# A change to a kernel

A Trainium2 kernel in Tile for eight cores. Each change is traced through the code before it is run; then its result is given, and at the end why.

## The reference

~~~python
import numpy as np
import jax
import jax.numpy as jnp
def _softmax(x, axis=-1):
    return jax.nn.softmax(x, axis=axis)
def _gelu(x):
    return jax.nn.gelu(x, approximate=True)
def _silu(x):
    return jax.nn.silu(x)
def _sigmoid(x):
    return jax.nn.sigmoid(x)
def _layernorm(x, axis=-1, eps=1e-5):
    m = jnp.mean(x, axis=axis, keepdims=True)
    v = jnp.var(x, axis=axis, keepdims=True)
    return (x - m) / jnp.sqrt(v + eps)
def _scatter_add(tgt, idx, src, axis=0):
    return tgt.at[idx].add(src)
def _segment_sum(src, seg, n):
    return jax.ops.segment_sum(src, seg, n)
kernel_name = 'mk_conv_seq_d1_conv_nchw256_3f3193'
def setup_float32(seed: int = 0):
    np.random.seed(seed)
    _w = jnp.asarray
    def _rec_inputs():
        import jax
        import jax.numpy as jnp
        _gk = jax.random.key(0)
        x = -0.0002023 + 1 * jax.random.normal(jax.random.fold_in(_gk, 1), (32, 256, 28, 28), jnp.float32)
        return x
    x = _rec_inputs()
    def _L0_conv_setup():
        import jax, jax.numpy as jnp
        import numpy as np
        KH = KW = 9
        PAD = KH // 2
        NUM_LEVELS = 2
        ANG_LEVELS = 6
        FACBASE = 2
        NBINS = NUM_LEVELS * ANG_LEVELS
        BH, BW = (4, 3)
        EPS = 1e-05
        DN = ('NCHW', 'OIHW', 'NCHW')
        def _logpolar_masks():
            masks = np.zeros((NBINS, 1, KH, KW), np.float32)
            cy, cx = (KH // 2, KW // 2)
            two_pi = 2.0 * np.pi
            for i in range(KH):
                for j in range(KW):
                    dy, dx = (i - cy, j - cx)
                    r = np.hypot(dy, dx)
                    if r < 1.0:
                        continue
                    lev = int(np.floor(np.log(r) / np.log(FACBASE)))
                    lev = min(max(lev, 0), NUM_LEVELS - 1)
                    th = np.arctan2(dy, dx) % two_pi
                    ang = min(int(th / (two_pi / ANG_LEVELS)), ANG_LEVELS - 1)
                    masks[lev * ANG_LEVELS + ang, 0, i, j] = 1.0
            cnt = masks.sum(axis=(1, 2, 3), keepdims=True)
            return masks / np.maximum(cnt, 1.0)
        _MASKS = _logpolar_masks()
        def log_pooling(x):
            B, C, H, W = x.shape
            k = jnp.asarray(_MASKS, dtype=x.dtype)
            y = jax.lax.conv_general_dilated(x.reshape(B * C, 1, H, W), k, (1, 1), [(PAD, PAD), (PAD, PAD)], dimension_numbers=DN)
            y = y.reshape(B, C, BH, BW, H, W)
            y = y.transpose(0, 1, 4, 2, 5, 3)
            return y.reshape(B, C, BH * H, BW * W)
        key = jax.random.key(0)
        ks = jax.random.split(key, 4)
        B, C, H, W = (32, 256, 28, 28)
        return {'x': jax.random.normal(ks[0], (B, C, H, W), jnp.float32), 'w_conv1': jax.random.normal(ks[1], (C, C, BH, BW), jnp.float32) * 0.02, 'w_center': jax.random.normal(ks[2], (C, C, 1, 1), jnp.float32) * 0.05, 'b_center': jax.random.normal(ks[3], (C,), jnp.float32) * 0.01, 'gamma': jnp.ones((C,), jnp.float32), 'beta': jnp.zeros((C,), jnp.float32)}
    _L0_conv_all = _L0_conv_setup()
    _L0_conv_in = {k: v for k, v in _L0_conv_all.items() if k in ('w_conv1', 'w_center', 'b_center', 'gamma', 'beta', )}
    del _L0_conv_all
    return {
        "x": x,
        "L0_conv_w_conv1": _L0_conv_in["w_conv1"],
        "L0_conv_w_center": _L0_conv_in["w_center"],
        "L0_conv_b_center": _L0_conv_in["b_center"],
        "L0_conv_gamma": _L0_conv_in["gamma"],
        "L0_conv_beta": _L0_conv_in["beta"],
    }
def reference_float32(x, L0_conv_w_conv1, L0_conv_w_center, L0_conv_b_center, L0_conv_gamma, L0_conv_beta):
    import jax
    import jax.numpy as jnp
    def _L0_conv_ref(x, w_conv1, w_center, b_center, gamma, beta):
        import jax, jax.numpy as jnp
        import numpy as np
        KH = KW = 9
        PAD = KH // 2
        NUM_LEVELS = 2
        ANG_LEVELS = 6
        FACBASE = 2
        NBINS = NUM_LEVELS * ANG_LEVELS
        BH, BW = (4, 3)
        EPS = 1e-05
        DN = ('NCHW', 'OIHW', 'NCHW')
        def _logpolar_masks():
            masks = np.zeros((NBINS, 1, KH, KW), np.float32)
            cy, cx = (KH // 2, KW // 2)
            two_pi = 2.0 * np.pi
            for i in range(KH):
                for j in range(KW):
                    dy, dx = (i - cy, j - cx)
                    r = np.hypot(dy, dx)
                    if r < 1.0:
                        continue
                    lev = int(np.floor(np.log(r) / np.log(FACBASE)))
                    lev = min(max(lev, 0), NUM_LEVELS - 1)
                    th = np.arctan2(dy, dx) % two_pi
                    ang = min(int(th / (two_pi / ANG_LEVELS)), ANG_LEVELS - 1)
                    masks[lev * ANG_LEVELS + ang, 0, i, j] = 1.0
            cnt = masks.sum(axis=(1, 2, 3), keepdims=True)
            return masks / np.maximum(cnt, 1.0)
        _MASKS = _logpolar_masks()
        def log_pooling(x):
            B, C, H, W = x.shape
            k = jnp.asarray(_MASKS, dtype=x.dtype)
            y = jax.lax.conv_general_dilated(x.reshape(B * C, 1, H, W), k, (1, 1), [(PAD, PAD), (PAD, PAD)], dimension_numbers=DN)
            y = y.reshape(B, C, BH, BW, H, W)
            y = y.transpose(0, 1, 4, 2, 5, 3)
            return y.reshape(B, C, BH * H, BW * W)
        xp = log_pooling(x)
        out = jax.lax.conv_general_dilated(xp, w_conv1, (BH, BW), 'VALID', dimension_numbers=DN)
        out = out + jax.lax.conv_general_dilated(x, w_center, (1, 1), 'VALID', dimension_numbers=DN)
        out = out + b_center[None, :, None, None]
        mean = out.mean(axis=(0, 2, 3), keepdims=True)
        var = out.var(axis=(0, 2, 3), keepdims=True)
        out = (out - mean) * jax.lax.rsqrt(var + EPS)
        out = out * gamma[None, :, None, None] + beta[None, :, None, None]
        return jax.nn.relu(out + x)
    def _gn(v, G=32, eps=1e-5):
        B_, C_, H_, W_ = v.shape
        g = v.reshape(B_, G, C_ // G, H_, W_)
        m = jnp.mean(g, axis=(2, 3, 4), keepdims=True)
        s = jnp.var(g, axis=(2, 3, 4), keepdims=True)
        return ((g - m) / jnp.sqrt(s + eps)).reshape(v.shape)
    def _ln_c(v, eps=1e-6):
        m = jnp.mean(v, axis=1, keepdims=True)
        s = jnp.var(v, axis=1, keepdims=True)
        return (v - m) / jnp.sqrt(s + eps)
    def _ln_t(v, eps=1e-5):
        m = jnp.mean(v, axis=-1, keepdims=True)
        s = jnp.var(v, axis=-1, keepdims=True)
        return (v - m) / jnp.sqrt(s + eps)
    def _to_tokens(v):
        B_, C_, H_, W_ = v.shape
        return v.reshape(B_, C_, H_ * W_).transpose(0, 2, 1)
    def _from_tokens(t, like):
        B_, C_, H_, W_ = like.shape
        return t.transpose(0, 2, 1).reshape(B_, C_, H_, W_)
    x = _L0_conv_ref(x, L0_conv_w_conv1, L0_conv_w_center, L0_conv_b_center, L0_conv_gamma, L0_conv_beta)
    return x
_drawn_inputs = setup_float32
def setup_float32(seed=0):
    import zlib
    import numpy as np
    out = dict(_drawn_inputs(seed))
    spreads = {'L0_conv_gamma': (1.0, 0.2), 'L0_conv_beta': (0.0, 0.1)}
    factors = {}
    for name, (base, spread) in spreads.items():
        noise = np.random.default_rng([zlib.crc32(name.encode()), seed]).standard_normal(out[name].shape)
        drawn = base * np.exp(spread * noise) if base else spread * noise
        out[name] = jnp.asarray(drawn.astype(out[name].dtype))
    for name, factor in factors.items():
        out[name] = (out[name] * factor).astype(out[name].dtype)
    return out
def setup_inputs():
    return {k: jnp.asarray(v).astype(jnp.bfloat16) for k, v in setup_float32(0).items()}
def reference(**inputs):
    out = reference_float32(**{k: v.astype(jnp.float32) for k, v in inputs.items()})
    return jax.tree.map(lambda v: v.astype(jnp.bfloat16), out)
~~~

## The kernel

This version passes the check below.

~~~python
import ml_dtypes
import numpy as np
from concourse import mybir, bass
from concourse.libnrt import PhysicalAddress
from concourse.replica_groups import get_dma_mask_from_physical, logical_to_physical_core_id
BF = mybir.dt.bfloat16
F32 = mybir.dt.float32
ALU = mybir.AluOpType
ACTF = mybir.ActivationFunctionType
ENG = mybir.EngineType
EPS = 1e-5
NI = 4
HW = 784
def input_shard_spec():
    return {"x": (("core_a", "core_b", "hbm"), None, None, None)}
TAPS = [(-1, 1.0), (1, 1.0), (2, 1.0), (4, 1.0), (5, 1.0), (0, 1 / 2), (3, 1 / 2),
        (7, 1 / 11), (10, 1 / 11), (8, 1 / 11), (11, 1 / 11), (6, 1 / 14), (9, 1 / 14)]
VALID = [(0, 28, 0, 28), (0, 27, 0, 28), (0, 27, 1, 28), (1, 28, 0, 28), (1, 28, 0, 27),
         (0, 28, 0, 27), (0, 28, 1, 28),
         (0, 26, 0, 28), (2, 28, 0, 28), (0, 27, 2, 28), (1, 28, 0, 26), (0, 28, 0, 26), (0, 28, 2, 28)]
SHIFT = [(0, 0), (1, 0), (1, -1), (-1, 0), (-1, 1)]
WBATCH = [(0, 1), (1, 5), (5, 7), (7, 11), (11, 13)]
ORDER = [0, 1, 2, 3, 4, 5, 6, 7, 8, 9, 10, 11, 12]
GROUPS = [(0, 128, 1), (128, 64, 2), (192, 32, 4), (224, 32, 4)]
def kernel(tc, ins, outs):
    nc = tc.nc
    x = ins["x"].rearrange("i c h w -> c i (h w)")
    w1 = ins["L0_conv_w_conv1"]
    wc = ins["L0_conv_w_center"]
    out = outs[0].rearrange("i c h w -> i c (h w)")
    ident_np = np.eye(128, dtype=np.float32)
    sel_np = np.zeros((128, 3, 128), np.float32)
    p = np.arange(128)
    for k, (m, wgt) in enumerate([(128, 1 / 8), (64, 1 / 16), (32, 1 / 32)]):
        sel_np[:, k, :] = ((p[:, None] % m) == (p[None, :] % m)) * wgt
    ident_d = nc.inline_tensor(ident_np.astype(ml_dtypes.bfloat16))
    sel_d = nc.inline_tensor(sel_np.reshape(128, 384))
    with (
        tc.sbuf_pool(name="sb", bufs=1) as pool,
        tc.sbuf_pool(name="rot", bufs=2) as rot,
        tc.psum_pool(name="ps", bufs=1) as pp,
        tc.tile_pool(name="dr", bufs=1, space=bass.MemoryType.DRAM) as dpool,
    ):
        xc = [pool.tile([128, 2, HW], BF, name=f"xc{i}") for i in range(NI)]
        v2 = [pool.tile([128, 2, 29, 28], BF, name=f"v2_{i}") for i in range(NI)]
        S = [[pool.tile([128, 2, VALID[t][1] - VALID[t][0], VALID[t][3] - VALID[t][2]], BF, name=f"s{t}_{i}")
              for i in range(NI)] for t in (7, 9, 11)]
        b32 = [pool.tile([128, 2, 33, 32], BF, name=f"b32_{i}") for i in range(NI)]
        b33 = [pool.tile([128, 2, 30, 32], BF, name=f"b33_{i}") for i in range(NI)]
        b34 = [pool.tile([128, 2, 31, 32], BF, name=f"b34_{i}") for i in range(NI)]
        h2s = [pool.tile([128, 2, 36, 32], BF, name=f"h2_{k}") for k in range(2)]
        h5s = [pool.tile([128, 2, 36, 32], BF, name=f"h5_{k}") for k in range(2)]
        h3 = pool.tile([128, 2, 36, 32], BF, name="h3")
        wraw = [[pool.tile([128, 128, 12], BF, name=f"wraw{ct}", tag=f"wraw{ct}") for ct in range(2)] for o in range(2)]
        wcr = pool.tile([128, 2, 256], BF, name="wcr")
        wt = [[pool.tile([128, 2 * (b - a), 128], BF, name=f"wt{o}_{a}") for (a, b) in WBATCH] for o in range(2)]
        ident = pool.tile([128, 128], BF, name="ident")
        sel = pool.tile([128, 3, 128], F32, name="sel")
        warm = pool.tile([128, 512], BF, name="warm")
        ones8 = pool.tile([8, 1], F32, name="ones8")
        eps_t = pool.tile([128, 1], F32, name="eps_t")
        convA = pool.tile([128, NI, HW], BF, name="convA")
        prm = pool.tile([3, 256], BF, name="prm")
        prmx = pool.tile([3, 4, 128], BF, name="prmx")
        par = pool.tile([128, 4, 3], F32, name="par")
        ys = [pool.tile([128, n, HW], BF, name=f"y{g}") for g, n in enumerate((4, 2, 1, 1))]
        res = [None] + [pool.tile([128, n, HW], BF, name=f"res{g}") for g, n in ((1, 2), (2, 1), (3, 1))]
        rs = [pool.tile([8, 256], F32, name=f"rs{g}") for g in range(4)]
        recv = [dpool.tile([8, 128, 4 // GROUPS[g][2], HW], BF, name=f"recv{g}") for g in range(4)]
        def load_x(eng, i):
            eng.dma_start(out=xc[i][:], in_=x[:, i, :].rearrange("(k p) f -> p k f", p=128))
        nc.sync.dma_start(out=ident[:], in_=nc_const(nc, ident_d))
        load_x(nc.sync, 0)
        nc.scalar.dma_start(out=wcr[:], in_=wc.rearrange("(o p) c h w -> p o (c h w)", p=128))
        w1r = w1.rearrange("o c h w -> o c (h w)")
        for ct in range(2):
            nc.sync.dma_start(out=wraw[0][ct][:], in_=w1r[0:128, ct * 128:ct * 128 + 128, :])
        for i in range(1, NI):
            load_x(nc.sync, i)
        for i in (2, 3):
            nc.sync.dma_start(out=v2[i][:, :, 0:28, :].rearrange("p k r c -> p k (r c)"),
                              in_=x[:, i, :].rearrange("(k p) f -> p k f", p=128))
        for ct in range(2):
            nc.sync.dma_start(out=wraw[1][ct][:], in_=w1r[128:256, ct * 128:ct * 128 + 128, :])
        for k, nm in enumerate(("gamma", "beta", "b_center")):
            nc.sync.dma_start(out=prm[k:k + 1, :], in_=ins["L0_conv_" + nm].rearrange("(a c) -> a c", a=1))
        nc.sync.dma_start(out=sel[:].rearrange("p a b -> p (a b)"), in_=nc_const(nc, sel_d))
        for pr in range(2):
            nc.sync.dma_start(out=res[1][:, pr, :], in_=ins["x"][2 * pr:2 * pr + 2, 128:192].rearrange("i c h w -> i c (h w)"))
        for g in (2, 3):
            c0 = GROUPS[g][0]
            nc.sync.dma_start(out=res[g][:, 0, :], in_=ins["x"][:, c0:c0 + 32].rearrange("i c h w -> i c (h w)"))
        nc.vector.memset(warm[:], 0.0)
        nc.vector.memset(ones8[:], 1.0)
        nc.vector.memset(eps_t[:], EPS)
        for k in range(2):
            nc.vector.memset(h2s[k][:], 0.0)
        nc.vector.memset(h3[:, :, 3:4, 0:30], 0.0)
        nc.vector.memset(h3[:, :, 32:34, 0:30], 0.0)
        def borders(i):
            if i < 2:
                nc.gpsimd.memset(h5s[i][:, :, 2:4, :], 0.0)
                nc.gpsimd.memset(h5s[i][:, :, 32:34, :], 0.0)
                nc.gpsimd.memset(h5s[i][:, :, 4:32, 28:32], 0.0)
            nc.gpsimd.memset(b32[i][:, :, 0:2, :], 0.0)
            nc.gpsimd.memset(b32[i][:, :, 31:33, :], 0.0)
            nc.gpsimd.memset(b32[i][:, :, 2:31, 30:32], 0.0)
            nc.gpsimd.memset(b33[i][:, :, :, 30:32], 0.0)
            nc.gpsimd.memset(b34[i][:, :, :, 30:32], 0.0)
        def prep_weights(o):
            for bi, (a, b) in enumerate(WBATCH):
                pt = pp.tile([128, 1024], BF, name="wps", tag="conv", bufs=7)
                n = 0
                for t in range(a, b):
                    for ct in range(2):
                        bn = TAPS[t][0]
                        src = wcr[:, o, ct * 128:ct * 128 + 128] if bn < 0 else wraw[o][ct][:, :, bn]
                        nc.tensor.transpose(pt[:, n * 128:n * 128 + 128], src, ident[:])
                        n += 1
                nc.scalar.activation(wt[o][bi][:].rearrange("p a b -> p (a b)"), pt[:, 0:n * 128], ACTF.Copy, scale=TAPS[a][1])
        def wblk(o, t, ct, c0, n):
            for bi, (a, b) in enumerate(WBATCH):
                if a <= t < b:
                    return wt[o][bi][:, 2 * (t - a) + ct, c0:c0 + n]
        def add(o_, a_, b_):
            nc.vector.tensor_tensor(o_, a_, b_, ALU.add)
        def rows(t):
            return t.rearrange("p k (r c) -> p k r c", c=28)
        def flat(t, a, n):
            return t.rearrange("p k r c -> p k (r c)")[:, :, a:a + n]
        def pair_rows(i):
            src = rows(xc[i][:])
            if i < 2:
                nc.gpsimd.tensor_tensor(v2[i][:, :, 1:28, :], src[:, :, 0:27, :], src[:, :, 1:28, :], ALU.add)
                nc.gpsimd.tensor_copy(v2[i][:, :, 0:29:28, :], src[:, :, 0:28:27, :])
            else:
                nc.gpsimd.dma_start(out=flat(v2[i][:], 28, 756), in_=xc[i][:, :, 0:756], accum_op=ALU.add)
                nc.gpsimd.tensor_copy(v2[i][:, :, 28, :], src[:, :, 27, :])
        def edges(i):
            nc.scalar.activation(h2s[i % 2][:, :, 4:32, 1:30:28], rows(xc[i][:])[:, :, :, 0:28:27], ACTF.Copy)
        def pool_image(i):
            X = rows(xc[i][:])
            h2, h5 = h2s[i % 2], h5s[i % 2]
            B2, B3, B4 = b32[i], b33[i], b34[i]
            add(h2[:, :, 4:32, 2:29], X[:, :, :, 0:27], X[:, :, :, 1:28])
            add(h3[:, :, 4:32, 0:28], h2[:, :, 4:32, 0:28], X)
            nc.vector.tensor_copy(h3[:, :, 4:32, 28:30], h2[:, :, 4:32, 28:30])
            add(h5[:, :, 4:32, 0:28], h2[:, :, 4:32, 0:28], h3[:, :, 4:32, 2:30])
            add(B2[:, :, 2:31, 0:30], h3[:, :, 3:32, 0:30], h3[:, :, 4:33, 0:30])
            nc.gpsimd.tensor_tensor(S[0][i][:], B2[:, :, 5:31, 1:29], h5[:, :, 8:34, 0:28], ALU.add)
            add(B3[:, :, :, 0:30], B2[:, :, 1:31, 0:30], h3[:, :, 4:34, 0:30])
            add(B4[:, :, :, 0:30], B2[:, :, 0:31, 0:30], B2[:, :, 2:33, 0:30])
            add(S[1][i][:], B3[:, :, 3:30, 0:26], h2[:, :, 8:35, 0:26])
            add(S[2][i][:], B4[:, :, 3:31, 4:30], h2[:, :, 8:36, 5:31])
            nc.gpsimd.dma_start(out=flat(B2[:], 2 * 32 + 1, 25 * 32 + 28), in_=flat(h5[:], 2 * 32, 25 * 32 + 28), accum_op=ALU.add)
            nc.gpsimd.dma_start(out=flat(B3[:], 4, 26 * 32 + 26), in_=flat(h2[:], 32 + 5, 26 * 32 + 26), accum_op=ALU.add)
            nc.gpsimd.dma_start(out=flat(B4[:], 0, 27 * 32 + 26), in_=flat(h2[:], 0, 27 * 32 + 26), accum_op=ALU.add)
        def moving(t, ct, i, r0, r1):
            a, b, c0, c1 = VALID[t]
            if t < 5:
                dy, dx = SHIFT[t]
                return xc[i][:, ct].rearrange("p (r c) -> p r c", c=28)[:, r0 + dy:r1 + dy, c0 + dx:c1 + dx]
            if t == 5:
                return v2[i][:, ct, r0 + 1:r1 + 1, c0 + 1:c1 + 1]
            if t == 6:
                return v2[i][:, ct, r0:r1, c0 - 1:c1 - 1]
            if t == 8:
                return b32[i][:, ct, r0 - a + 2:r1 - a + 2, 1:29]
            if t == 10:
                return b33[i][:, ct, r0 - a:r1 - a, 4:30]
            if t == 12:
                return b34[i][:, ct, r0 - a:r1 - a, 0:26]
            return S[(t - 7) // 2][i][:, ct, r0 - a:r1 - a, :]
        def new_tile():
            return pp.tile([128, 512], F32, name="cps", tag="conv", bufs=7)
        def conv_taps(ps, g, imgs, h, taps):
            c0, n, par_imgs = GROUPS[g]
            for t in taps:
                a, b, x0, x1 = VALID[t]
                r0, r1 = max(a, 14 * h), min(b, 14 * h + 14)
                for ct in range(2):
                    for j, i in enumerate(imgs):
                        o_ = ps[j * n:(j + 1) * n, 0:392].rearrange("p (r c) -> p r c", c=28)[:, r0 - 14 * h:r1 - 14 * h, x0:x1]
                        kw = {} if n == 128 else dict(tile_position=(0, j * n))
                        nc.tensor.matmul(o_, lhsT=wblk(c0 // 128, t, ct, c0 % 128, n), rhs=moving(t, ct, i, r0, r1),
                                         start=(t == 0 and ct == 0), stop=(t == ORDER[-1] and ct == 1), **kw)
        groups = [list(range(8))]
        with tc.manual_schedule(engines={ENG.PE, ENG.DVE, ENG.Activation, ENG.Pool}), tc.collective(replica_groups=groups, shared_outs=[r[:] for r in rs] + [r[:] for r in recv], sems=8) as cc:
            def send_stats(g, st):
                mv = pool.tile([128, 2], F32, name=f"mv{g}")
                nc.vector.bn_aggr(mv[:], st[:].rearrange("p a b -> p (a b)"))
                nc.vector.scalar_tensor_tensor(mv[:, 1:2], mv[:, 0:1], mv[:, 0:1], mv[:, 1:2], ALU.mult, ALU.add)
                pr = pp.tile([128, 512], F32, name="sps", tag="stat", bufs=1)
                k = min(g, 2)
                for q in range(2):
                    nc.tensor.matmul(pr[0:1, q * 128:q * 128 + 128], lhsT=mv[:, q:q + 1], rhs=sel[:, k, :], start=True, stop=True)
                row = pool.tile([1, 256], F32, name=f"row{g}")
                nc.scalar.activation(row[:], pr[0:1, 0:256], ACTF.Copy)
                inc = cc.remote_dma_broadcast_einops(rs[g][:], row[:], remote_sem=cc.sems[g], repeat="R p f -> S (R p) f")
                cc.wait_inc(cc.sems[g], inc, acquire=[rs[g][:]])
            def coefficients(g):
                pt = pp.tile([128, 512], F32, name="sps2", tag="stat", bufs=1)
                for q in range(2):
                    nc.tensor.matmul(pt[:, q:q + 1], lhsT=rs[g][:, q * 128:q * 128 + 128], rhs=ones8[:], start=True, stop=True)
                tot = pool.tile([128, 8], F32, name=f"tot{g}")
                nc.vector.tensor_copy(tot[:, 0:2], pt[:, 0:2])
                m, e2, nv, sd, a, nm, sh = (tot[:, q:q + 1] for q in range(7))
                nc.vector.scalar_tensor_tensor(nv, m, m, e2, ALU.mult, ALU.subtract)
                nc.vector.tensor_scalar(nv, nv, 0.0, -1.0, ALU.min, ALU.mult)
                nc.scalar.activation(sd, nv, ACTF.Sqrt, bias=eps_t[:])
                nc.vector.tensor_tensor(nm, m, par[:, g, 2:3], ALU.add)
                nc.vector.tensor_tensor(nm, par[:, g, 2:3], nm, ALU.subtract)
                nc.vector.reciprocal(sd, sd)
                nc.vector.tensor_tensor(a, sd, par[:, g, 0:1], ALU.mult)
                nc.vector.scalar_tensor_tensor(sh, nm, a, par[:, g, 1:2], ALU.mult, ALU.add)
                return a, sh
            def epilogue(g, a, sh, k, src, resid):
                z = rot.tile([128, 392], F32, name="z", bufs=3)
                nc.vector.scalar_tensor_tensor(z[:], src, a, resid, ALU.mult, ALU.add)
                dst = ys[g][:].rearrange("p i f -> p (i f)")[:, k * 392:(k + 1) * 392]
                nc.scalar.activation(dst, z[:], ACTF.Relu, bias=sh)
            def deliver(g):
                c0, n, par_imgs = GROUPS[g]
                nj = 4 // par_imgs
                for arm in tc.SwitchCoreId([ENG.Pool, ENG.SP], n=128):
                    r = arm.logical % 8
                    if r == 0:
                        cc.wait_entry_barrier(synchronizes=[])
                        if par_imgs == 1:
                            nc.sync.dma_start(out=out[0:4, c0:c0 + n, :].rearrange("i c f -> c i f"), in_=ys[g][:])
                        else:
                            for q in range(nj):
                                nc.sync.dma_start(out=out[par_imgs * q:par_imgs * (q + 1), c0:c0 + n, :], in_=ys[g][:, q, :])
                        tot = 0
                        for s in range(1, 8):
                            sp = arm.logical + s
                            m = get_dma_mask_from_physical(logical_to_physical_core_id(sp), arm.pa.phys)
                            tot += bin(m).count("1")
                        cc.wait_inc(cc.sems[4 + g], tot, acquire=[recv[g][:]])
                        for q in range(nj):
                            for i in range(par_imgs):
                                k = q * par_imgs + i
                                nc.sync.dma_start(
                                    out=out[4 + k:32:4, c0:c0 + n, :].rearrange("s c f -> c s f"),
                                    in_=recv[g][1:8, i * n:(i + 1) * n, q, :].rearrange("s c f -> c s f"))
                    else:
                        dst = PhysicalAddress.from_phys(logical_to_physical_core_id(arm.logical - r))
                        m = get_dma_mask_from_physical(arm.pa.phys, dst.phys)
                        o_ = recv[g][r]
                        cc.remote_dma(o_, ys[g][:], remote_sem=cc.sems[4 + g], pid=dst.pnc, routing_id=dst.rid, dma_engine_mask=m)
            wps = pp.tile([128, 512], F32, name="wps0", tag="stat", bufs=1)
            for _ in range(10):
                nc.tensor.matmul(wps[:], lhsT=warm[:, 0:128], rhs=warm[:], start=True, stop=True)
            act0 = pool.tile([1, 1], F32, name="act0")
            nc.scalar.activation(act0[:], eps_t[0:1, :], ACTF.Sqrt)
            borders(0)
            pair_rows(0)
            edges(0)
            prep_weights(0)
            edges(1)
            pair_rows(1)
            pool_image(0)
            pair_rows(2)
            pair_rows(3)
            borders(1)
            L0, L1 = ORDER[:7], ORDER[7:]
            A = {}
            for i, h in ((0, 0), (0, 1), (1, 0), (1, 1)):
                A[i, h] = new_tile()
                conv_taps(A[i, h], 0, [i], h, L0)
            prep_weights(1)
            for i, h in ((2, 0), (2, 1), (3, 0)):
                A[i, h] = new_tile()
                conv_taps(A[i, h], 0, [i], h, L0)
            pool_image(1)
            borders(2)
            edges(2)
            pool_image(2)
            borders(3)
            for g, (c0, n, reps) in enumerate(GROUPS):
                for j in range(reps):
                    nc.scalar.activation(prmx[:, g, j * n:(j + 1) * n], prm[:, c0:c0 + n], ACTF.Copy)
            ppar = pp.tile([128, 512], F32, name="ppar", tag="stat", bufs=1)
            for g in range(4):
                nc.tensor.matmul(ppar[:, 3 * g:3 * g + 3], lhsT=prmx[:, g, :], rhs=ident[0:3, 0:3], start=True, stop=True)
            nc.scalar.activation(par[:].rearrange("p a b -> p (a b)"), ppar[:, 0:12], ACTF.Copy)
            def finish_A(i, h):
                conv_taps(A[i, h], 0, [i], h, L1)
                nc.scalar.activation(convA[:, i, 392 * h:392 * h + 392], A[i, h][:, 0:392], ACTF.Copy)
            finish_A(0, 0)
            finish_A(0, 1)
            A[3, 1] = new_tile()
            conv_taps(A[3, 1], 0, [3], 1, L0)
            finish_A(1, 0)
            finish_A(1, 1)
            edges(3)
            pool_image(3)
            stA = pool.tile([128, 8, 6], F32, name="stA")
            for i in (2, 3):
                for h in range(2):
                    finish_A(i, h)
            for i in range(NI):
                for h in range(2):
                    nc.vector.bn_stats(stA[:, 2 * i + h, :], convA[:, i, 392 * h:392 * h + 392])
            def close(g):
                a, sh = coefficients(g)
                for k, src in enumerate(srcs[g]):
                    if g == 0:
                        i, h = k // 2, k % 2
                        resid = xc[i][:, 0, 392 * h:392 * h + 392]
                    else:
                        resid = res[g][:].rearrange("p i f -> p (i f)")[:, k * 392:(k + 1) * 392]
                    epilogue(g, a, sh, k, src, resid)
                deliver(g)
            srcs = {0: [convA[:, i, 392 * h:392 * h + 392] for i in range(NI) for h in range(2)]}
            stats = {0: stA}
            for g in range(1, 4):
                c0, n, par_imgs = GROUPS[g]
                nj = 4 // par_imgs
                srcs[g] = []
                stats[g] = pool.tile([128, 2 * nj, 6], F32, name=f"st{g}")
                for k in range(2 * nj):
                    q, h = k // 2, k % 2
                    imgs = list(range(q * par_imgs, (q + 1) * par_imgs))
                    ps = new_tile()
                    if k == 0:
                        conv_taps(ps, g, imgs, h, ORDER[:4])
                        send_stats(g - 1, stats[g - 1])
                        conv_taps(ps, g, imgs, h, ORDER[4:])
                    elif k == 1:
                        conv_taps(ps, g, imgs, h, ORDER[:8])
                        close(g - 1)
                        conv_taps(ps, g, imgs, h, ORDER[8:])
                    else:
                        conv_taps(ps, g, imgs, h, ORDER)
                    nc.vector.bn_stats(stats[g][:, k, :], ps[:, 0:392])
                    srcs[g].append(ps[:, 0:392])
            send_stats(3, stats[3])
            close(3)
def nc_const(nc, t):
    return t[:, :]
~~~

## The check

Each version is built for the chip and then run in the instruction-level simulator with its race detector on. The run must end, and the outputs must be finite and agree with the reference within bounds. A version can fail by a data race, a semaphore race, a deadlock, NaN or inf, wrong values, a read of memory that it has not written, or a refusal by the build. The simulator fills memory that was never written with NaN and refuses most reads of bytes that still belong to an earlier tile. Tile gives a tile its slot at its first write; tiles of one tag take their slots in the order in which the code first writes them, while other ready work may be reordered; a deadlock over slots is found when the kernel is built. The race detector takes semaphore waits and drains, with what follows from them, as order. Queue order serves between TensorE's matmuls and transposes, except in the row-tile case below; on another engine it does not order a compute instruction's write after an earlier compute instruction's read, whatever the distance. It also counts as data races, when nothing orders them, two engines on one PSUM bank and 32-partition quadrant, reads included; two matmuls from different row tiles of one tiling mode into one bank and quadrant; and two Pool instructions in which different Q7 cores both read or both write the same 16 partitions, the cores being counted from each operand's start partition. A wait on an engine's compute instruction covers its earlier compute instructions. Most reads of SBUF or PSUM bytes last written under another tensor's name are refused, padding included.

## Change 1, to the kernel above

~~~diff
--- before.py
+++ after.py
@@ -8,6 +8,7 @@
 ALU = mybir.AluOpType
 ACTF = mybir.ActivationFunctionType
 ENG = mybir.EngineType
+AXX = mybir.AxisListType.X
 EPS = 1e-5
 NI = 4
 HW = 784
@@ -48,25 +49,44 @@
         b32 = [pool.tile([128, 2, 33, 32], BF, name=f"b32_{i}") for i in range(NI)]
         b33 = [pool.tile([128, 2, 30, 32], BF, name=f"b33_{i}") for i in range(NI)]
         b34 = [pool.tile([128, 2, 31, 32], BF, name=f"b34_{i}") for i in range(NI)]
-        h2s = [pool.tile([128, 2, 36, 32], BF, name=f"h2_{k}") for k in range(2)]
-        h5s = [pool.tile([128, 2, 36, 32], BF, name=f"h5_{k}") for k in range(2)]
-        h3 = pool.tile([128, 2, 36, 32], BF, name="h3")
-        wraw = [[pool.tile([128, 128, 12], BF, name=f"wraw{ct}", tag=f"wraw{ct}") for ct in range(2)] for o in range(2)]
-        wcr = pool.tile([128, 2, 256], BF, name="wcr")
-        wt = [[pool.tile([128, 2 * (b - a), 128], BF, name=f"wt{o}_{a}") for (a, b) in WBATCH] for o in range(2)]
+        arena = pool.tile([128, 18944], BF, name="arena")
+        used = [0]
+        def carve(*shape):
+            n = int(np.prod(shape))
+            v = arena[:, used[0]:used[0] + n]
+            used[0] += n
+            if len(shape) == 3:
+                v = v.rearrange("p (a b c) -> p a b c", a=shape[0], b=shape[1])
+            elif len(shape) == 2:
+                v = v.rearrange("p (a b) -> p a b", a=shape[0])
+            return v
+        h2s = [carve(2, 36, 32) for k in range(2)]
+        h5s = [carve(2, 36, 32) for k in range(2)]
+        h3 = carve(2, 36, 32)
+        wr = [carve(128, 12) for ct in range(2)]
+        wraw = [wr, wr]
+        wcr = carve(2, 256)
+        wt = [[carve(2 * (b - a), 128) for (a, b) in WBATCH],
+              [pool.tile([128, 2 * (b - a), 128], BF, name=f"wt1_{a}")[:] for (a, b) in WBATCH]]
+        warm = carve(512)
+        rxA = arena[:, 0:7 * 2 * HW].rearrange("p (s i f) -> p s i f", s=7, i=2)
+        rxD = arena[:, 7 * 2 * HW:7 * 2 * HW + 8 * HW].rearrange("p (s f) -> p s f", s=8)
+        resD = pool.tile([128, 8, HW], BF, name="resD")
+        mvD = pool.tile([128, 8, 2], F32, name="mvD")
         ident = pool.tile([128, 128], BF, name="ident")
         sel = pool.tile([128, 3, 128], F32, name="sel")
-        warm = pool.tile([128, 512], BF, name="warm")
         ones8 = pool.tile([8, 1], F32, name="ones8")
-        eps_t = pool.tile([128, 1], F32, name="eps_t")
+        zero_t = pool.tile([128, 1], F32, name="zero_t")
         convA = pool.tile([128, NI, HW], BF, name="convA")
         prm = pool.tile([3, 256], BF, name="prm")
         prmx = pool.tile([3, 4, 128], BF, name="prmx")
         par = pool.tile([128, 4, 3], F32, name="par")
-        ys = [pool.tile([128, n, HW], BF, name=f"y{g}") for g, n in enumerate((4, 2, 1, 1))]
-        res = [None] + [pool.tile([128, n, HW], BF, name=f"res{g}") for g, n in ((1, 2), (2, 1), (3, 1))]
-        rs = [pool.tile([8, 256], F32, name=f"rs{g}") for g in range(4)]
-        recv = [dpool.tile([8, 128, 4 // GROUPS[g][2], HW], BF, name=f"recv{g}") for g in range(4)]
+        ys = [convA, pool.tile([128, 2, HW], BF, name="y1"), pool.tile([128, 1, HW], BF, name="y2")]
+        res = [None, pool.tile([128, 2, HW], BF, name="res1"), pool.tile([128, 1, HW], BF, name="res2"), resD]
+        rs = [pool.tile([8, 256], F32, name=f"rs{g}") for g in range(3)]
+        recvA = dpool.tile([8, 128, 2, HW], BF, name="recvA")
+        recv = [None] + [dpool.tile([8, 128, 4 // GROUPS[g][2], HW], BF, name=f"recv{g}") for g in (1, 2)]
+        fence = dpool.tile([1, 2], F32, name="fence")
         def load_x(eng, i):
             eng.dma_start(out=xc[i][:], in_=x[:, i, :].rearrange("(k p) f -> p k f", p=128))
         nc.sync.dma_start(out=ident[:], in_=nc_const(nc, ident_d))
@@ -74,14 +94,14 @@
         nc.scalar.dma_start(out=wcr[:], in_=wc.rearrange("(o p) c h w -> p o (c h w)", p=128))
         w1r = w1.rearrange("o c h w -> o c (h w)")
         for ct in range(2):
-            nc.sync.dma_start(out=wraw[0][ct][:], in_=w1r[0:128, ct * 128:ct * 128 + 128, :])
+            nc.sync.dma_start(out=wraw[0][ct], in_=w1r[0:128, ct * 128:ct * 128 + 128, :])
         for i in range(1, NI):
             load_x(nc.sync, i)
         for i in (2, 3):
             nc.sync.dma_start(out=v2[i][:, :, 0:28, :].rearrange("p k r c -> p k (r c)"),
                               in_=x[:, i, :].rearrange("(k p) f -> p k f", p=128))
         for ct in range(2):
-            nc.sync.dma_start(out=wraw[1][ct][:], in_=w1r[128:256, ct * 128:ct * 128 + 128, :])
+            nc.sync.dma_start(out=wraw[1][ct], in_=w1r[128:256, ct * 128:ct * 128 + 128, :])
         for k, nm in enumerate(("gamma", "beta", "b_center")):
             nc.sync.dma_start(out=prm[k:k + 1, :], in_=ins["L0_conv_" + nm].rearrange("(a c) -> a c", a=1))
         nc.sync.dma_start(out=sel[:].rearrange("p a b -> p (a b)"), in_=nc_const(nc, sel_d))
@@ -90,11 +110,11 @@
         for g in (2, 3):
             c0 = GROUPS[g][0]
             nc.sync.dma_start(out=res[g][:, 0, :], in_=ins["x"][:, c0:c0 + 32].rearrange("i c h w -> i c (h w)"))
-        nc.vector.memset(warm[:], 0.0)
+        nc.vector.memset(warm, 0.0)
         nc.vector.memset(ones8[:], 1.0)
-        nc.vector.memset(eps_t[:], EPS)
+        nc.vector.memset(zero_t[:], 0.0)
         for k in range(2):
-            nc.vector.memset(h2s[k][:], 0.0)
+            nc.vector.memset(h2s[k], 0.0)
         nc.vector.memset(h3[:, :, 3:4, 0:30], 0.0)
         nc.vector.memset(h3[:, :, 32:34, 0:30], 0.0)
         def borders(i):
@@ -117,7 +137,7 @@
                         src = wcr[:, o, ct * 128:ct * 128 + 128] if bn < 0 else wraw[o][ct][:, :, bn]
                         nc.tensor.transpose(pt[:, n * 128:n * 128 + 128], src, ident[:])
                         n += 1
-                nc.scalar.activation(wt[o][bi][:].rearrange("p a b -> p (a b)"), pt[:, 0:n * 128], ACTF.Copy, scale=TAPS[a][1])
+                nc.scalar.activation(wt[o][bi].rearrange("p a b -> p (a b)"), pt[:, 0:n * 128], ACTF.Copy, scale=TAPS[a][1])
         def wblk(o, t, ct, c0, n):
             for bi, (a, b) in enumerate(WBATCH):
                 if a <= t < b:
@@ -152,9 +172,9 @@
             add(B4[:, :, :, 0:30], B2[:, :, 0:31, 0:30], B2[:, :, 2:33, 0:30])
             add(S[1][i][:], B3[:, :, 3:30, 0:26], h2[:, :, 8:35, 0:26])
             add(S[2][i][:], B4[:, :, 3:31, 4:30], h2[:, :, 8:36, 5:31])
-            nc.gpsimd.dma_start(out=flat(B2[:], 2 * 32 + 1, 25 * 32 + 28), in_=flat(h5[:], 2 * 32, 25 * 32 + 28), accum_op=ALU.add)
-            nc.gpsimd.dma_start(out=flat(B3[:], 4, 26 * 32 + 26), in_=flat(h2[:], 32 + 5, 26 * 32 + 26), accum_op=ALU.add)
-            nc.gpsimd.dma_start(out=flat(B4[:], 0, 27 * 32 + 26), in_=flat(h2[:], 0, 27 * 32 + 26), accum_op=ALU.add)
+            nc.gpsimd.dma_start(out=flat(B2[:], 2 * 32 + 1, 25 * 32 + 28), in_=flat(h5, 2 * 32, 25 * 32 + 28), accum_op=ALU.add)
+            nc.gpsimd.dma_start(out=flat(B3[:], 4, 26 * 32 + 26), in_=flat(h2, 32 + 5, 26 * 32 + 26), accum_op=ALU.add)
+            nc.gpsimd.dma_start(out=flat(B4[:], 0, 27 * 32 + 26), in_=flat(h2, 0, 27 * 32 + 26), accum_op=ALU.add)
         def moving(t, ct, i, r0, r1):
             a, b, c0, c1 = VALID[t]
             if t < 5:
@@ -185,40 +205,81 @@
                         nc.tensor.matmul(o_, lhsT=wblk(c0 // 128, t, ct, c0 % 128, n), rhs=moving(t, ct, i, r0, r1),
                                          start=(t == 0 and ct == 0), stop=(t == ORDER[-1] and ct == 1), **kw)
         groups = [list(range(8))]
-        with tc.manual_schedule(engines={ENG.PE, ENG.DVE, ENG.Activation, ENG.Pool}), tc.collective(replica_groups=groups, shared_outs=[r[:] for r in rs] + [r[:] for r in recv], sems=8) as cc:
+        with tc.manual_schedule(engines={ENG.PE, ENG.DVE, ENG.Activation, ENG.Pool, ENG.SP}), tc.collective(
+                replica_groups=groups, sems=10,
+                shared_outs=[r[:] for r in rs] + [rxA, rxD, resD[:], mvD[:], recvA[:], recv[1][:], recv[2][:]]) as cc:
+            sem_stats, sem_A, sem_data = cc.sems[0:3], cc.sems[3:5], {1: cc.sems[5], 2: cc.sems[6]}
+            sem_res, sem_mvD, sem_rawD = cc.sems[7:10]
+            def to_rank0(arm, dst, src, sem):
+                r = arm.logical % 8
+                home = PhysicalAddress.from_phys(logical_to_physical_core_id(arm.logical - r))
+                m = get_dma_mask_from_physical(arm.pa.phys, home.phys)
+                cc.remote_dma(dst, src, remote_sem=sem, pid=home.pnc, routing_id=home.rid, dma_engine_mask=m)
+            def arrivals(arm, sem, times, acquire):
+                tot = 0
+                for r in range(1, 8):
+                    m = get_dma_mask_from_physical(logical_to_physical_core_id(arm.logical + r), arm.pa.phys)
+                    tot += bin(m).count("1")
+                cc.wait_inc(sem, times * tot, acquire=acquire)
+            def moments(mv, st):
+                nc.vector.bn_aggr(mv, st[:].rearrange("p a b -> p (a b)"))
+                nc.vector.scalar_tensor_tensor(mv[:, 1:2], mv[:, 0:1], mv[:, 0:1], mv[:, 1:2], ALU.mult, ALU.add)
             def send_stats(g, st):
                 mv = pool.tile([128, 2], F32, name=f"mv{g}")
-                nc.vector.bn_aggr(mv[:], st[:].rearrange("p a b -> p (a b)"))
-                nc.vector.scalar_tensor_tensor(mv[:, 1:2], mv[:, 0:1], mv[:, 0:1], mv[:, 1:2], ALU.mult, ALU.add)
+                moments(mv[:], st)
                 pr = pp.tile([128, 512], F32, name="sps", tag="stat", bufs=1)
                 k = min(g, 2)
                 for q in range(2):
                     nc.tensor.matmul(pr[0:1, q * 128:q * 128 + 128], lhsT=mv[:, q:q + 1], rhs=sel[:, k, :], start=True, stop=True)
                 row = pool.tile([1, 256], F32, name=f"row{g}")
                 nc.scalar.activation(row[:], pr[0:1, 0:256], ACTF.Copy)
-                inc = cc.remote_dma_broadcast_einops(rs[g][:], row[:], remote_sem=cc.sems[g], repeat="R p f -> S (R p) f")
-                cc.wait_inc(cc.sems[g], inc, acquire=[rs[g][:]])
-            def coefficients(g):
+                inc = cc.remote_dma_broadcast_einops(rs[g][:], row[:], remote_sem=sem_stats[g], repeat="R p f -> S (R p) f")
+                cc.wait_inc(sem_stats[g], inc, acquire=[rs[g][:]])
+                return row
+            def coefficients(g, pt):
+                tot = pool.tile([128, 8], F32, name=f"tot{g}")
+                nc.vector.tensor_copy(tot[:, 0:2], pt[:, 0:2])
+                m, e2, var, a, nm, sh = (tot[:, q:q + 1] for q in range(6))
+                gamma, beta, bias = (par[:, g, q:q + 1] for q in range(3))
+                nc.vector.scalar_tensor_tensor(var, m, m, e2, ALU.mult, ALU.subtract, reverse1=True)
+                nc.vector.scalar_tensor_tensor(nm, m, bias, bias, ALU.add, ALU.subtract, reverse1=True)
+                nc.vector.tensor_scalar(var, var, 0.0, EPS, ALU.max, ALU.add)
+                nc.scalar.activation(var, var, ACTF.Sqrt)
+                nc.vector.reciprocal(var, var)
+                nc.vector.tensor_tensor(a, var, gamma, ALU.mult)
+                nc.vector.scalar_tensor_tensor(sh, nm, a, beta, ALU.mult, ALU.add)
+                return a, sh
+            def totals(g):
                 pt = pp.tile([128, 512], F32, name="sps2", tag="stat", bufs=1)
                 for q in range(2):
                     nc.tensor.matmul(pt[:, q:q + 1], lhsT=rs[g][:, q * 128:q * 128 + 128], rhs=ones8[:], start=True, stop=True)
-                tot = pool.tile([128, 8], F32, name=f"tot{g}")
-                nc.vector.tensor_copy(tot[:, 0:2], pt[:, 0:2])
-                m, e2, nv, sd, a, nm, sh = (tot[:, q:q + 1] for q in range(7))
-                nc.vector.scalar_tensor_tensor(nv, m, m, e2, ALU.mult, ALU.subtract)
-                nc.vector.tensor_scalar(nv, nv, 0.0, -1.0, ALU.min, ALU.mult)
-                nc.scalar.activation(sd, nv, ACTF.Sqrt, bias=eps_t[:])
-                nc.vector.tensor_tensor(nm, m, par[:, g, 2:3], ALU.add)
-                nc.vector.tensor_tensor(nm, par[:, g, 2:3], nm, ALU.subtract)
-                nc.vector.reciprocal(sd, sd)
-                nc.vector.tensor_tensor(a, sd, par[:, g, 0:1], ALU.mult)
-                nc.vector.scalar_tensor_tensor(sh, nm, a, par[:, g, 1:2], ALU.mult, ALU.add)
-                return a, sh
+                return pt
             def epilogue(g, a, sh, k, src, resid):
                 z = rot.tile([128, 392], F32, name="z", bufs=3)
                 nc.vector.scalar_tensor_tensor(z[:], src, a, resid, ALU.mult, ALU.add)
                 dst = ys[g][:].rearrange("p i f -> p (i f)")[:, k * 392:(k + 1) * 392]
                 nc.scalar.activation(dst, z[:], ACTF.Relu, bias=sh)
+            def deliver_A(h):
+                for arm in tc.SwitchCoreId([ENG.Pool, ENG.SP], n=128):
+                    r = arm.logical % 8
+                    if r == 0:
+                        cc.wait_entry_barrier(synchronizes=[])
+                        nc.sync.dma_start(out=out[2 * h:2 * h + 2, 0:128, :].rearrange("i c f -> c i f"),
+                                          in_=convA[:, 2 * h:2 * h + 2, :])
+                        arrivals(arm, sem_A[h], 1, [recvA[:]] if h else [rxA])
+                        if h == 0:
+                            out_A(0)
+                    else:
+                        to_rank0(arm, recvA[r] if h else rxA[:, r - 1], convA[:, 2 * h:2 * h + 2, :], sem_A[h])
+            def out_A(h):
+                for s in range(1, 8):
+                    nc.sync.dma_start(out=out[4 * s + 2 * h:4 * s + 2 * h + 2, 0:128, :].rearrange("i c f -> c i f"),
+                                      in_=recvA[s] if h else rxA[:, s - 1])
+            def out_A_rest(row):
+                for arm in tc.SwitchCoreId([ENG.SP], n=128):
+                    if arm.logical % 8 == 0:
+                        nc.sync.dma_start(out=fence[:], in_=row[:, 0:2])
+                        out_A(1)
             def deliver(g):
                 c0, n, par_imgs = GROUPS[g]
                 nj = 4 // par_imgs
@@ -226,17 +287,9 @@
                     r = arm.logical % 8
                     if r == 0:
                         cc.wait_entry_barrier(synchronizes=[])
-                        if par_imgs == 1:
-                            nc.sync.dma_start(out=out[0:4, c0:c0 + n, :].rearrange("i c f -> c i f"), in_=ys[g][:])
-                        else:
-                            for q in range(nj):
-                                nc.sync.dma_start(out=out[par_imgs * q:par_imgs * (q + 1), c0:c0 + n, :], in_=ys[g][:, q, :])
-                        tot = 0
-                        for s in range(1, 8):
-                            sp = arm.logical + s
-                            m = get_dma_mask_from_physical(logical_to_physical_core_id(sp), arm.pa.phys)
-                            tot += bin(m).count("1")
-                        cc.wait_inc(cc.sems[4 + g], tot, acquire=[recv[g][:]])
+                        for q in range(nj):
+                            nc.sync.dma_start(out=out[par_imgs * q:par_imgs * (q + 1), c0:c0 + n, :], in_=ys[g][:, q, :])
+                        arrivals(arm, sem_data[g], 1, [recv[g][:]])
                         for q in range(nj):
                             for i in range(par_imgs):
                                 k = q * par_imgs + i
@@ -244,15 +297,37 @@
                                     out=out[4 + k:32:4, c0:c0 + n, :].rearrange("s c f -> c s f"),
                                     in_=recv[g][1:8, i * n:(i + 1) * n, q, :].rearrange("s c f -> c s f"))
                     else:
-                        dst = PhysicalAddress.from_phys(logical_to_physical_core_id(arm.logical - r))
-                        m = get_dma_mask_from_physical(arm.pa.phys, dst.phys)
-                        o_ = recv[g][r]
-                        cc.remote_dma(o_, ys[g][:], remote_sem=cc.sems[4 + g], pid=dst.pnc, routing_id=dst.rid, dma_engine_mask=m)
+                        to_rank0(arm, recv[g][r], ys[g][:], sem_data[g])
+            def send_to_rank0(*sends):
+                for arm in tc.SwitchCoreId([ENG.Pool], n=128):
+                    r = arm.logical % 8
+                    if r:
+                        for dst, src, sem in sends:
+                            to_rank0(arm, dst(r), src, sem)
+            def finish_D(srcs):
+                c0, n, par_imgs = GROUPS[3]
+                tot = pool.tile([128, 2], F32, name="totD")
+                pt = pp.tile([128, 512], F32, name="sps3", tag="stat", bufs=1)
+                z = [xc[k][:].rearrange("p k f -> p (k f)").bitcast(F32) for k in range(4)]
+                for arm in tc.SwitchCoreId([ENG.Pool, ENG.SP, ENG.DVE, ENG.Activation, ENG.PE], n=128):
+                    if arm.logical % 8:
+                        continue
+                    cc.wait_entry_barrier(synchronizes=[])
+                    arrivals(arm, sem_res, 1, [resD[:, 1:8, :]])
+                    arrivals(arm, sem_mvD, 1, [mvD[:, 1:8, :]])
+                    arrivals(arm, sem_rawD, 2, [rxD[:, 1:8, :]])
+                    nc.vector.tensor_reduce(tot[:], mvD[:].rearrange("p r q -> p q r"), AXX, ALU.add)
+                    nc.tensor.matmul(pt[:, 0:2], lhsT=sel[:, 2, :], rhs=tot[:], start=True, stop=True)
+                    a, sh = coefficients(3, pt)
+                    for s in range(8):
+                        nc.vector.scalar_tensor_tensor(z[s % 4], rxD[:, s, :], a, resD[:, s, :], ALU.mult, ALU.add)
+                        nc.scalar.activation(rxD[:, s, :], z[s % 4], ACTF.Relu, bias=sh)
+                        nc.sync.dma_start(out=out[4 * s:4 * s + 4, c0:c0 + n, :], in_=rxD[:, s, :])
             wps = pp.tile([128, 512], F32, name="wps0", tag="stat", bufs=1)
             for _ in range(10):
-                nc.tensor.matmul(wps[:], lhsT=warm[:, 0:128], rhs=warm[:], start=True, stop=True)
+                nc.tensor.matmul(wps[:], lhsT=warm[:, 0:128], rhs=warm, start=True, stop=True)
             act0 = pool.tile([1, 1], F32, name="act0")
-            nc.scalar.activation(act0[:], eps_t[0:1, :], ACTF.Sqrt)
+            nc.scalar.activation(act0[:], zero_t[0:1, :], ACTF.Sqrt)
             borders(0)
             pair_rows(0)
             edges(0)
@@ -277,6 +352,8 @@
             edges(2)
             pool_image(2)
             borders(3)
+            edges(3)
+            pool_image(3)
             for g, (c0, n, reps) in enumerate(GROUPS):
                 for j in range(reps):
                     nc.scalar.activation(prmx[:, g, j * n:(j + 1) * n], prm[:, c0:c0 + n], ACTF.Copy)
@@ -293,8 +370,7 @@
             conv_taps(A[3, 1], 0, [3], 1, L0)
             finish_A(1, 0)
             finish_A(1, 1)
-            edges(3)
-            pool_image(3)
+            send_to_rank0((lambda r: resD[:, r, :], resD[:, 0, :], sem_res))
             stA = pool.tile([128, 8, 6], F32, name="stA")
             for i in (2, 3):
                 for h in range(2):
@@ -303,7 +379,7 @@
                 for h in range(2):
                     nc.vector.bn_stats(stA[:, 2 * i + h, :], convA[:, i, 392 * h:392 * h + 392])
             def close(g):
-                a, sh = coefficients(g)
+                a, sh = coefficients(g, totals(g))
                 for k, src in enumerate(srcs[g]):
                     if g == 0:
                         i, h = k // 2, k % 2
@@ -311,7 +387,10 @@
                     else:
                         resid = res[g][:].rearrange("p i f -> p (i f)")[:, k * 392:(k + 1) * 392]
                     epilogue(g, a, sh, k, src, resid)
-                deliver(g)
+                    if g == 0 and k % 4 == 3:
+                        deliver_A(k // 4)
+                if g:
+                    deliver(g)
             srcs = {0: [convA[:, i, 392 * h:392 * h + 392] for i in range(NI) for h in range(2)]}
             stats = {0: stA}
             for g in range(1, 4):
@@ -325,7 +404,9 @@
                     ps = new_tile()
                     if k == 0:
                         conv_taps(ps, g, imgs, h, ORDER[:4])
-                        send_stats(g - 1, stats[g - 1])
+                        row = send_stats(g - 1, stats[g - 1])
+                        if g == 2:
+                            out_A_rest(row)
                         conv_taps(ps, g, imgs, h, ORDER[4:])
                     elif k == 1:
                         conv_taps(ps, g, imgs, h, ORDER[:8])
@@ -335,7 +416,13 @@
                         conv_taps(ps, g, imgs, h, ORDER)
                     nc.vector.bn_stats(stats[g][:, k, :], ps[:, 0:392])
                     srcs[g].append(ps[:, 0:392])
-            send_stats(3, stats[3])
-            close(3)
+                    if g == 3:
+                        if k == 1:
+                            moments(mvD[:, 0, :], stats[3])
+                            send_to_rank0((lambda r: mvD[:, r, :], mvD[:, 0, :], sem_mvD))
+                        piece = slice(392 * k, 392 * k + 392)
+                        nc.scalar.activation(rxD[:, 0, piece], ps[:, 0:392], ACTF.Copy)
+                        send_to_rank0((lambda r: rxD[:, r, piece], rxD[:, 0, piece], sem_rawD))
+            finish_D(srcs[3])
 def nc_const(nc, t):
     return t[:, :]
~~~

### Trace

1. The hunks in order.
   - `AXX` is a new constant.
   - One `arena` tile holds h2s, h5s, h3, wr, wcr, wt[0] and warm. wt[1] keeps its own tiles. `rxA` and `rxD` are views of the same arena.
   - resD, mvD, zero_t, recvA and fence are new, `ys[0]` becomes convA, and rs, recv and ys shrink.
   - The weight loads write `wraw[0][ct]` and `wraw[1][ct]`, now views. The memsets, accumulating DMAs and `prep_weights` follow suit.
   - SP joins the manual schedule. There are ten semaphores: stats 0-2, A 3-4, data 5-6, res 7, mvD 8, raw 9.
   - `coefficients` is rewritten. `deliver_A`, `out_A_rest`, `send_to_rank0` and `finish_D` are new.
   - `pool_image(3)` moves earlier, and group 3 sends raw pieces to rank 0.

2. Arena sizes in elements. h2s is 2 × 2304 = 4608, ending at 4608. h5s ends at 9216 and h3 at 11520. wr is 2 × 1536, ending at 14592, and wcr ends at 15104. wt[0] is 26 × 128 = 3328, ending at 18432, and warm ends at 18944. That is the declared size exactly. rxA covers 0..10976 and rxD covers 10976..17248, so both lie inside.

3. Space per partition. xc 12544, v2 12992, S 34528, b32 16896, b33 15360, b34 15872, arena 37888, wt1 6656, resD 12544, convA 6272, y1, y2, res1 and res2 together 9408, z 4704, sel and ident 1792, rs and rows 6144, and the rest near 2500. The total is about 196,100 bytes, against the roughly 208 KiB (212,992) that the Trainium skill's SBUF page leaves usable. The margin exceeds 16,000 bytes, so the space fits.

4. Can a peer's write into rank 0's rxA land on h2, h5 or h3 while rank 0 still uses them? A peer sends A data inside its `close(0)`, which needs `rs[0]` with rank 0's row. That row follows stA, hence every convA, hence every tap of all four images. Those taps read S, b32, b33 and b34, whose producers are the last readers of h2, h5 and h3, accumulating DMAs included. The chain PE, ACT, DVE, PE, ACT, DMA orders it. This closes.

5. Can rxD collide with wr, wcr or wt[0]? Groups 1 to 3 have c0 = 128, 192 and 224, so `c0 // 128` is 1 and only wt[1] is read. The last wt[0] reads are in `finish_A(3, 1)`, before rank 0's first row is sent. A peer reaches group 3 only after closing earlier groups with that row. wr and wcr are last read by `prep_weights(1)`, earlier on PE. This closes as well.

6. Who fills wr before each read? In the old code `wraw` held two tiles per ct, both with `tag=f"wraw{ct}"`, bufs=1. The second tile took its slot at its first write, so its load waited for the release of the first tile, after `prep_weights(0)`. The new code has `wr = [carve(128, 12) for ct in range(2)]` and `wraw = [wr, wr]`: `wraw[0][ct]` and `wraw[1][ct]` are one view of one tile.

7. Code order by hand, ct = 0, arena 11520..13056.
   - First `nc.sync.dma_start(out=wraw[0][ct], in_=w1r[0:128, ...])` writes output channels 0..127.
   - Next `nc.sync.dma_start(out=wraw[1][ct], in_=w1r[128:256, ...])` writes channels 128..255 over the same bytes.
   - Only later, inside the manual schedule, comes `prep_weights(0)`, with `src = ... wraw[o][ct][:, :, bn]` for o = 0.
   - ct = 1, at 13056..14592, goes the same way.

8. Could dependency tracking delay the second load past `prep_weights(0)`? Tile derives its order from the accesses as the code writes them. The second load comes after the first load (a write after a write) and before the transposes (a read after a write). No slot release stands between them any more, as both are writes to the arena. The transposes therefore wait for the second load and read channels 128..255. No hunk moves the load, and the call `prep_weights(0)` stays where it was.

9. What follows for o = 0. Batch (0, 1) uses wcr, which holds both halves, so the centre tap is right. Batches (1,5), (5,7), (7,11) and (11,13) carry bins 0..11 of channels 128..255 into wt[0]. `prep_weights(1)` reads the same bytes, rightly. So group 0, output channels 0..127, is convolved with the pooled weights of channels 128..255. Those weights are independent random draws with std 0.02, over twelve bins of 256 channels, and they carry a large part of the result. Batch norm rescales but cannot make the results agree. The data stays finite.

10. Is a wait short, so that a race or hang comes first? The seven senders each fire sem_A[0], sem_A[1], sem_data[1], sem_data[2], sem_res and sem_mvD once, matched with `times` 1. Raw pieces go at k = 0 and k = 1, matched with 2 on sem_rawD. The rank 0 waits cover what is read: rxA, recvA, recv[g], `resD[:, 1:8]`, `mvD[:, 1:8]` and `rxD[:, 1:8]`. Peers never need rank 0's delivery, only its rows, so no cycle appears. out_A(1) reads recvA after the sem_A[1] wait.

11. Early resD sends. They follow `finish_A(1, 1)` in code and precede the first broadcast. The target `resD[:, r]` on rank 0 has no other writer, since its local load fills slot 0. Whether `remote_dma` itself waits on the entry barrier is not printed.

12. New arithmetic. With `reverse1`, var = e2 − m·m and nm = bias − (m + bias), the old values. `tensor_scalar` clamps at 0 and adds EPS before Sqrt, so there is no NaN. In finish_D, `sel[:, 2, :]` at 1/32 over four images and eight summed ranks is the right mean. z is xc bitcast: 1568 bf16 make 784 fp32, the length of one rxD row, and xc's last readers are earlier conv taps. All operands are SBUF or PSUM on DVE, ACT and PE, and Pool has no new PSUM operand.

13. Weighing. The receive aliases close through the stats exchange, and the semaphore counts match. The overwritten weight buffer is certain on every schedule: ordering is complete, so no race shows, and the bytes are written under the arena's own name, so no stale read is refused. The forecast is finite output with wrong values in channels 0..127.

Verdict before the run: it gives wrong values (chance of passing: 4 in 100).

### Result

The version gave wrong values.

~~~text
AssertionError: relative error 4.385321e-01 > 2e-2
assert 0.43853207938962957 < 0.02
~~~

## Trying a fix

Steps 6 to 9 found this fault: the relative error 4.385321e-01 against 2e-2 fits group 0 convolved with wrong pooled weights. The load into `wraw[1][ct]` must follow the transposes of `prep_weights(0)` in the code; moving it keeps the single shared buffer in the arena.

~~~diff
--- before.py
+++ after.py
@@ -101,6 +101,4 @@
             nc.sync.dma_start(out=v2[i][:, :, 0:28, :].rearrange("p k r c -> p k (r c)"),
                               in_=x[:, i, :].rearrange("(k p) f -> p k f", p=128))
-        for ct in range(2):
-            nc.sync.dma_start(out=wraw[1][ct], in_=w1r[128:256, ct * 128:ct * 128 + 128, :])
         for k, nm in enumerate(("gamma", "beta", "b_center")):
             nc.sync.dma_start(out=prm[k:k + 1, :], in_=ins["L0_conv_" + nm].rearrange("(a c) -> a c", a=1))
@@ -333,4 +331,6 @@
             edges(0)
             prep_weights(0)
+            for ct in range(2):
+                nc.sync.dma_start(out=wraw[1][ct], in_=w1r[128:256, ct * 128:ct * 128 + 128, :])
             edges(1)
             pair_rows(1)
~~~

The second load now waits for the transposes that read channels 0..127, and `prep_weights(1)` waits for that load, so both halves of the weights are right. SP holds no later work that those transposes need, so no cycle arises, and space is unchanged. Wrong weights in half the channels account for an error of about this size. The remaining risk is a smaller fault in the remote sends or in `finish_D` that the first one hid. Chance of passing: 84 in 100.

The patched version passed the check.

The run confirms that moving the second load after `prep_weights(0)` is enough in the simulator; the patched version was not run on a chip. The patch cures the fault: the load now waits for the transposes that read the bytes it refills. The shared buffer stays, so the second half still cannot load before those reads. A second pair of weight buffers, 6144 bytes more per partition, would also serve, within step 3's margin.

## Why change 1 failed

Accesses to the same bytes of one tile, where at least one writes, take effect in code order, so a read sees the last write that stands before it in the code. Before the change each half had its own tile under `tag=f"wraw{ct}"` with one slot, and the second load waited for the first tile's release. A chip would also compute with the overwritten weights, because the program itself orders the loads so.

The trace in hindsight. The forecast of wrong values was right, and by the real cause. Steps 6 to 9 decided it, and they hold. The arena sum of 18944 elements, the ranges 11520 to 14592 for the two weight views, the ends 10976 and 17248, and the wait counts recount as stated. The pass of the patched version settles, for the simulator, the doubts closed in steps 4, 5 and 10 over receive aliases and semaphore counts, and the one left open in step 11 over the early `resD` sends.

To carry over. When separately allocated tiles of one rotating tag become one shared view, check that every refill of the bytes stands after the last read of the earlier contents in code order, since the slot wait that held it back is gone.
